# Filler matmuls at the end of each layer's tile loop, and per-block waits between the late sums' transposes and the next layer's feature matmuls

A Trainium2 kernel in raw Bass, reviewed for correctness before it was run.

## The reference

~~~python
import numpy as np
import jax
import jax.numpy as jnp
def _softmax(x, axis=-1):
    return jax.nn.softmax(x, axis=axis)
def _gelu(x):
    return jax.nn.gelu(x, approximate=True)
def _silu(x):
    return jax.nn.silu(x)
def _sigmoid(x):
    return jax.nn.sigmoid(x)
def _layernorm(x, axis=-1, eps=1e-05):
    m = jnp.mean(x, axis=axis, keepdims=True)
    v = jnp.var(x, axis=axis, keepdims=True)
    return (x - m) / jnp.sqrt(v + eps)
def _scatter_add(tgt, idx, src, axis=0):
    return tgt.at[idx].add(src)
def _segment_sum(src, seg, n):
    return jax.ops.segment_sum(src, seg, n)
kernel_name = 'mk_gnn_resnorm_d2_gnn_r32_673f43'
def setup_inputs(seed: int=0):
    np.random.seed(seed)
    _w = jnp.asarray
    def _rec_inputs():
        import jax
        import jax.numpy as jnp
        _gk = jax.random.key(seed)
        x = 0.5001 + 0.2887 * jax.random.normal(jax.random.fold_in(_gk, 1), (3125, 128), jnp.float32)
        _s = jax.random.randint(jax.random.fold_in(_gk, 2), (50000,), 0, 3125, jnp.int32)
        _d = jax.random.randint(jax.random.fold_in(_gk, 3), (50000,), 0, 3125, jnp.int32)
        _loop = jnp.arange(3125, dtype=jnp.int32)
        src = jnp.concatenate([_s, _d, _loop])
        dst = jnp.concatenate([_d, _s, _loop])
        _o = jnp.argsort(dst, stable=True)
        src = src[_o]
        dst = dst[_o]
        edge_type_9 = jax.random.randint(jax.random.fold_in(_gk, 12), (103125,), 0, 9, jnp.int32)
        return (x, src, dst, edge_type_9)
    x, src, dst, edge_type_9 = _rec_inputs()
    def _L0_gnn_setup():
        import jax, jax.numpy as jnp
        import numpy as np
        N_NODES = 50000
        HIDDEN = 128
        N_REL = 9
        N_LAYERS = 3
        N_EDGES = 18750
        key = jax.random.key(seed)
        k1, k2, k3, k4, k5 = jax.random.split(key, 5)
        edge_index = jax.random.randint(k1, (2, N_EDGES), 0, N_NODES, dtype=jnp.int64 if jax.config.jax_enable_x64 else jnp.int32)
        edge_type = jax.random.randint(k2, (N_EDGES,), 0, N_REL, dtype=edge_index.dtype)
        embeddings = jax.random.uniform(k3, (N_NODES, HIDDEN), dtype=jnp.float32)
        weights = jax.random.uniform(k4, (N_LAYERS, N_REL, HIDDEN, HIDDEN), dtype=jnp.float32)
        biases = jax.random.uniform(k5, (N_LAYERS, N_REL, HIDDEN), dtype=jnp.float32)
        return {'edge_index': edge_index, 'edge_type': edge_type, 'embeddings': embeddings, 'weights': weights, 'biases': biases}
    _L0_gnn_all = _L0_gnn_setup()
    _L0_gnn_in = {k: v for k, v in _L0_gnn_all.items() if k in ('weights', 'biases')}
    del _L0_gnn_all
    def _L1_gnn_setup():
        import jax, jax.numpy as jnp
        import numpy as np
        N_NODES = 1250
        N_EDGES = 20000
        D_FEAT = 128
        key = jax.random.key(seed)
        k1, k2, k3, k4 = jax.random.split(key, 4)
        x = jax.random.normal(k1, (N_NODES, D_FEAT), dtype=jnp.float32)
        beta = jax.random.uniform(k2, (1,), dtype=jnp.float32)
        row = jax.random.randint(k3, (N_EDGES,), 0, N_NODES)
        col = (row + 1 + jax.random.randint(k4, (N_EDGES,), 0, N_NODES - 1)) % N_NODES
        edge_index = jnp.stack([row, col]).astype(jnp.int64)
        return {'x': x, 'beta': beta, 'edge_index': edge_index}
    _L1_gnn_all = _L1_gnn_setup()
    _L1_gnn_in = {k: v for k, v in _L1_gnn_all.items() if k in ('beta',)}
    del _L1_gnn_all
    return {'x': x, 'src': src, 'dst': dst, 'edge_type_9': edge_type_9, 'L0_gnn_weights': _L0_gnn_in['weights'], 'L0_gnn_biases': _L0_gnn_in['biases'], 'L1_gnn_beta': _L1_gnn_in['beta']}
def reference(x, src, dst, edge_type_9, L0_gnn_weights, L0_gnn_biases, L1_gnn_beta):
    import jax
    import jax.numpy as jnp
    def _L0_gnn_ref(edge_index, edge_type, embeddings, weights, biases):
        import jax, jax.numpy as jnp
        import numpy as np
        N_NODES = 50000
        HIDDEN = 128
        N_REL = 9
        N_LAYERS = 3
        N_EDGES = 18750
        L = weights.shape[0]
        N = embeddings.shape[0]
        dest = edge_index[0]
        src = edge_index[1]
        out = embeddings
        for l in range(L):
            X = jnp.einsum('ne,ref->rnf', out, weights[l])
            msg = X[edge_type, src] + biases[l][edge_type]
            hidden = jax.ops.segment_sum(msg, dest, num_segments=N)
            if l + 1 < L:
                hidden = jax.nn.relu(hidden)
            out = hidden
        return out
    def _L1_gnn_ref(x, beta, edge_index):
        import jax, jax.numpy as jnp
        import numpy as np
        N_NODES = 1250
        N_EDGES = 20000
        D_FEAT = 128
        num_nodes = x.shape[0]
        row, col = (edge_index[0], edge_index[1])
        loop = jnp.arange(num_nodes, dtype=row.dtype)
        row = jnp.concatenate([row, loop])
        col = jnp.concatenate([col, loop])
        norm = jnp.linalg.norm(x, axis=1)
        alpha = jnp.sum(x[row] * x[col], axis=1) / (norm[row] * norm[col])
        alpha = alpha * beta[0]
        amax = jax.ops.segment_max(alpha, row, num_segments=num_nodes)
        alpha = jnp.exp(alpha - amax[row])
        denom = jax.ops.segment_sum(alpha, row, num_segments=num_nodes)
        alpha = alpha / denom[row]
        out = jax.ops.segment_sum(alpha[:, None] * x[col], row, num_segments=num_nodes)
        return out
    edge_index = jnp.stack([src, dst])
    x = _layernorm(x + _L0_gnn_ref(edge_index, edge_type_9, x, L0_gnn_weights, L0_gnn_biases), axis=-1)
    x = _layernorm(x + _L1_gnn_ref(x, L1_gnn_beta, edge_index), axis=-1)
    return x
_drawn_inputs = setup_inputs
def setup_inputs(seed=0):
    import zlib
    import numpy as np
    out = dict(_drawn_inputs(seed))
    spreads = {}
    factors = {}
    for name, (base, spread) in spreads.items():
        noise = np.random.default_rng([zlib.crc32(name.encode()), seed]).standard_normal(out[name].shape)
        drawn = base * np.exp(spread * noise) if base else spread * noise
        out[name] = jnp.asarray(drawn.astype(out[name].dtype))
    for name, factor in factors.items():
        out[name] = (out[name] * factor).astype(out[name].dtype)
    return out
~~~

## The kernel before

This version passed the check below.

Parts that the change does not touch are left out, as marked.

~~~python
from contextlib import ExitStack
import concourse.bass as bass
from concourse import mybir
F32 = mybir.dt.float32
BF16 = mybir.dt.bfloat16
F16 = mybir.dt.float16
I32 = mybir.dt.int32
I16 = mybir.dt.int16
ALU = mybir.AluOpType
ACT = mybir.ActivationFunctionType
AX = mybir.AxisListType
P = 128
U = 8
HALF = 4
RB = 102
GR = 62
BODY = 24
PAIRS = 8
SLOTS = 4
BIG = 1.0e30
EPS = 1e-05
X0 = 6
KR = 28
KS = 14
ROW_BIT = 15
DIGIT = 11
ROW = 12
WHOLE = 1023
def gnn_program(nc, x, src, dst, edge_type, weights, biases, beta, out):
    N, D = x.shape
    E = src.shape[0]
    L, R = weights.shape[0], weights.shape[1]
    NB = -(-N // P)
    NP = NB * P
    LAST = N - (NB - 1) * P
    RF = R * D
    ET = -(-E // (P * U)) * U
    FULL = E // ET
    REST = E - FULL * ET
    assert D == P and FULL == P - 1
    MB = -(-N // RB)
    NK = MB + 1
    PAD_ROW = MB * RB
    NT = -(-((E + MB * (P - 1)) // P) // BODY) * BODY
    TURNS = NT // BODY
    KW = NT + BODY
    GT = -(-E // P)
    LAP = MB - 1
    ROUNDS = GT // GR
    assert GT + LAP <= NT and ROUNDS * GR == GT and GR >= LAP + BODY and NT % PAIRS == 0 and PAIRS % SLOTS == 0
    SLOT_SHIFT = 16
    SLOT_MUL = -(-(1 << SLOT_SHIFT) // GR)
    assert GT * SLOT_MUL < 1 << 24 and all(t * SLOT_MUL >> SLOT_SHIFT == t // GR for t in range(GT))
    HN = -(-MB // SLOTS)
    TC = -(-NT // P)
    PW = P + 32
    SLO = [max(0, P * c - 32) for c in range(TC)]
    SHI = [min(GT, P * c + P) for c in range(TC)]
    assert LAP <= 32
    CP = 332
    EP = ET - CP
    HW = NT // 2
    ROW_SHIFT = 19
    ROW_MUL = -(-(1 << ROW_SHIFT) // RB)
    BLOCK_SHIFT = 10
    NINTH_SHIFT = 13
    NINTH_MUL = -(-(1 << NINTH_SHIFT) // R)
    JB = 5
    JOINT_MUL = -(-(1 << BLOCK_SHIFT) // JB)
    assert PAD_ROW * ROW_MUL < 1 << 24 and all(n * ROW_MUL >> ROW_SHIFT == n // RB for n in range(PAD_ROW + 1))
    assert all(n * NINTH_MUL >> NINTH_SHIFT == n // R for n in range(P % R * (R * NP // P) + P))
    assert all(b * JOINT_MUL >> BLOCK_SHIFT == b // JB for b in range(NB))
    assert CP <= REST and EP % KR == 0 and KR % KS == 0 and HW <= 512 and NT <= 1 << DIGIT
    assert BODY % PAIRS == 0 and BODY % U == 0 and U == 2 * SLOTS and ET <= KW and NT % SLOTS == 0
    assert R * NP < 1 << ROW_BIT and RB <= P and ROW_BIT + 7 <= 2 * DIGIT and NB % JB == 0 and PAD_ROW <= NP
    G3 = 3 * D
    XC = RF // G3
    XU = 5
    XB = 3
    XQ = NB * XC
    assert NB % XU == 0 and RF % G3 == 0
    XN = NB // XU
    BANKS = -(-NP // 512)
    assert BANKS == 7
    WIDTH = [min(512, NP - 512 * c) for c in range(BANKS)]
    EARLY = NB // XU - 1
    BLOCKS = [range(XU * k, XU * k + XU) for k in range(EARLY)]
    LATE_BLOCKS = range(XU * EARLY, NB)
    REACH = [P * XU * (k + 1) // RB + 1 if P * XU * (k + 1) % RB else P * XU * (k + 1) // RB for k in range(EARLY)]
    GROUPS = [range(REACH[k - 1] if k else 0, REACH[k]) for k in range(EARLY)]
    CUT = P * XU * EARLY // RB
    LATE_GROUPS, AGAIN_GROUPS = range(CUT, MB), range(0, CUT)
    AGAIN_BLOCKS = range(0, XU * EARLY)
    AT_TURN = [-(-(REACH[k] * NT // MB + BODY) // BODY) for k in range(EARLY)]
    PIECES = [1] * (NB - 1) + [XC]
    PAIR_BANKS, ALL_BANKS = (6, 7), (5, 6, 7)
    EARLY_STORES = [EARLY + PIECES[b] for b in LATE_BLOCKS]
    ALL_STORES = [EARLY + n for n in EARLY_STORES]
    assert AT_TURN[-1] < TURNS and all(a < b for a, b in zip(AT_TURN, AT_TURN[1:]))
    STORE_AT = {}
    for k in range(EARLY):
        for j, b in enumerate(BLOCKS[k]):
            STORE_AT[AT_TURN[k] * BODY + 12 + 2 * j] = b
    assert len(STORE_AT) == len(AGAIN_BLOCKS) and max(STORE_AT) < GT
    CG = NB // JB
    CW = JB * RB
    assert CG <= 8 - XB and CW <= 512 and SLOTS * D <= 512
    CB = 10
    CR = 5
    CTURNS = -(-NT // CB)
    CQ = CTURNS * CB
    QUIET = {TURNS * l + i for l in range(L) for i in (0, TURNS - 1)} - {0}
    CELLS_IN = [n for n in range(L * TURNS) if n not in QUIET]
    assert CTURNS <= len(CELLS_IN) and CELLS_IN[CTURNS - 1] < L * TURNS - 8
    CELLS_IN = {n: k for k, n in enumerate(CELLS_IN[0:CTURNS])}
    LAST_USE = NT - SLOTS
    assert GT + LAP <= LAST_USE
    assert CB % CR == 0 and CQ + CR < KW
    PARTS = [[] for _ in range(BODY)]
    for n in range(CG * CB):
        PARTS[n * BODY // (CG * CB)].append((n // CG, n % CG))
    BL = 3
    SC = BL * P
    CHUNKS = -(-NB // BL)
    SB = [min(BL, NB - BL * c) for c in range(CHUNKS)]
    SR = [min(P, MB * RB - P * (BL * c + n - 1)) for c, n in enumerate(SB)]
    SW = [P * (n - 1) + w for n, w in zip(SB, SR)]
    SK = CHUNKS * NB
    JL = 5
    SLICES = SK // JL
    VW = D + 1
    assert NB % JL == 0 and SC <= 512 and BL * VW <= 512 and SR[-1] >= LAST
    assert all(w == P for w in SR[:-1]) and SB[-1] == 1
    TO_TURN, TO_TOP, TO_SHIFT, LEAD = 2, 3, 5, NB + 7
    TO_PV, TO_OUT = LEAD + 2, LEAD + 4
    RING = 38
    assert RING >= TO_PV + 2
    table = nc.dram_tensor("scattered_edges", (P * NT, 1), I32, kind="Internal").ap()
    xts = [nc.dram_tensor("x_of_type", (R * NP, D), F32, kind="Internal").ap()]
    xts += [nc.dram_tensor(f"x_of_type_in_layer{l}", (R * NP, D), F32, kind="Internal").ap() for l in range(1, L)]
    counts = nc.dram_tensor("edge_counts", (NB, P, NP), F32, kind="Internal").ap()
    absent = nc.dram_tensor("edge_absent", (NB, P, NP), BF16, kind="Internal").ap()
    with ExitStack() as ctx:
        def sb(name, shape, dt=F32):
            return ctx.enter_context(nc.sbuf_tensor(name, shape, dt))
        def sem(name):
            return ctx.enter_context(nc.semaphore(name))
        nodes = sb("nodes", [P, NB, D + 1])
        wsb = sb("wsb", [P, L * R, D])
        bias = sb("bias", [P, L * RF])
        hB = sb("hB", [P, NP])
        ident = sb("ident", [P, P])
        negi = sb("negi", [P, P], BF16)
        diag = sb("diag", [P, 3 * P], BF16)
        zerob = sb("zerob", [P, 512], BF16)
        ones = sb("ones", [P, P])
        iota_w = sb("iota_w", [P, RB])
        steps_down = sb("steps_down", [P, CG * P], F16)
        x0st = sb("x0st", [P, X0 - 2, 3 * D])
        arrays = sb("arrays", [P, 9, KW])
        gix, b7, tab = (arrays[:, n, :].bitcast(I32) for n in (0, 2, 3))
        rowf, wide, blk, key1, key2 = (arrays[:, n, :] for n in (1, 4, 5, 6, 7))
        blkt = arrays[:, 8, :].bitcast(I32)
        endcol = sb("endcol", [P, 1])
        basecol = sb("basecol", [P, 1])
        ends = sb("ends", [P, MB], I32)
        betab = sb("betab", [P, 1])
        big = sb("big", [P, 1])
        oh = sb("oh", [P, U, P])
        sm = sb("sm", [P, 11, NK])
        smi = sb("smi", [P, 3, NK], I32)
        number = sb("number", [P, TC])
        tilecol = sb("tilecol", [P, TC])
        shiftcol = sb("shiftcol", [P, 1])
        stats = sb("stats", [P, NB, 6])
        mv = sb("mv", [P, NB, 2])
        top = sb("top", [P, NB])
        rden = sb("rden", [P, NB])
        overrun = sb("overrun", [P, EARLY + 1])
        again_made = sb("again_made", [P, 2], I32)
        REGION = 26900
        region = sb("region", [P, REGION])
        used = [0]
        def part(words, dt=F32):
            a = region[:, used[0]:used[0] + words]
            used[0] += words
            assert used[0] <= REGION, used[0]
            return a if dt == F32 else a.bitcast(dt)
        HALF_ET = ET // 2
        RAISE = float(1 << 17)
# ... lines 191 to 208 left out
        HALF_TURNS = CTURNS // 2
# ... lines 210 to 254 left out
        ps = ctx.enter_context(nc.psum_tensor("ps", [P, 8, 512], F32))
# ... lines 256 to 279 left out
        s_srt = sem("s_srt")
        s_feat = sem("s_feat")
        s_tn = sem("s_tn")
        s_xm = sem("s_xm")
# ... lines 284 to 321 left out
        UNITS, CONSTANTS, BIAS_PARTS = 15, 21, 33
# ... lines 323 to 345 left out
        def _(dve):
# ... lines 347 to 359 left out
            step(nc_.memset(typei[:, REST:ET], 0), "cleared")
            nc_.memset(zerob[:, :], 0.0)
            nc_.memset(nodes[:, :, D:VW], 1.0)
            nc_.memset(big[:, :], BIG)
# ... lines 364 to 371 left out
            H = 2 * NK
# ... lines 373 to 386 left out
            nc_.tensor_scalar(smi[:, 0, :], smi[:, 0, :], P - 1, None, ALU.bitwise_and)
            step(nc_.tensor_scalar(tot, tot, 1.0, None, ALU.min))
            step(nc_.tensor_tensor(til, smi[:, 1, :], smi[:, 2, :], ALU.subtract))
            step(nc_.tensor_tensor(til, til, tot, ALU.mult))
# ... lines 391 to 399 left out
            step(nc_.tensor_copy(base_h[0:H, :], digit_i[0:H, :]), "bases")
            step(nc_.tensor_scalar(posi, posi, float(MB - 1), -float(RB), ALU.min, ALU.mult))
            step(nc_.tensor_tensor(posi, srci, posi, ALU.add))
            step(nc_.scalar_tensor_tensor(out=word, in0=dsti, scalar=float(R), in1=typei,
# ... lines 404 to 407 left out
            def place(lo, n, first):
                for b in range(NK):
# ... lines 410 to 412 left out
                    if b < 2:
                        nc_.tensor_copy(a, made).then_inc(s_bm, 1)
                    else:
                        dve.wait_ge(s_bm, k - 1)
                        nc_.tensor_tensor(a, a, made, ALU.max).then_inc(s_bm, 1)
# ... lines 418 to 436 left out
            for k in range(EARLY):
                ins = nc_.tensor_scalar(overrun[:, k:k + 1], te[:, REACH[k] - 1:REACH[k]], float(AT_TURN[k] * BODY), None, ALU.is_gt)
            step(ins)
            step(nc_.tensor_reduce(overrun[:, EARLY:EARLY + 1], overrun[:, 0:EARLY], AX.X, ALU.max))
# ... lines 441 to 458 left out
            def plan(k):
# ... lines 460 to 475 left out
                elif k == 7:
                    step(nc_.tensor_scalar(tile_i, tile, float(GT - 1), None, ALU.min))
                elif k == 8:
                    step(nc_.tensor_scalar(lap, tile_i, float(SLOT_MUL), None, ALU.mult))
# ... lines 480 to 486 left out
                elif k == 12:
                    nc_.tensor_scalar(tile_due, tile_i.rearrange("p (k n u) -> p k n u", u=SLOTS, n=PAIRS // SLOTS)[:, :, :, SLOTS - 1],
                                      1.0, None, ALU.add)
                else:
                    c = k - 13
                    w = min(P, NT - P * c)
                    nc_.tensor_scalar(pick[0:w, c, 0:SHI[c] - SLO[c]], iota_s[0:w, SLO[c]:SHI[c]], tilecol[0:w, c:c + 1],
                                      None, ALU.is_equal)
            MIDWAY = range(8, 8 + 2 * (13 + TC), 2)
# ... lines 496 to 537 left out
            step(nc_.tensor_scalar(g, g, (1 << ROW_BIT) - 1, None, ALU.bitwise_and))
            step(nc_.tensor_scalar(g, g, float(R * NP - 1), None, ALU.min))
            nc_.tensor_copy(rowf[:, NT:KW], rowf[:, 0:BODY])
            step(nc_.tensor_scalar(v, g, 7, None, ALU.arith_shift_right))
            step(nc_.tensor_scalar(w, g, P - 1, None, ALU.bitwise_and))
# ... lines 543 to 551 left out
            step(nc_.scalar_tensor_tensor(out=key2[:, 0:NT], in0=v, scalar=float(RB), in1=rowf[:, 0:NT],
                                          op0=ALU.mult, op1=ALU.add))
            step(nc_.tensor_scalar(wide[:, 0:NT], rowf[:, 0:NT], 0.0, 10000.0, ALU.min, ALU.mult))
            step(nc_.tensor_tensor(key2[:, 0:NT], key2[:, 0:NT], wide[:, 0:NT], ALU.add))
            step(nc_.tensor_scalar(wide[:, 0:NT], rowf[:, 0:NT], RB - 0.5, 10000.0, ALU.is_gt, ALU.mult))
# ... lines 557 to 565 left out
            def take_tiles(l, i):
                first, cells = NT * l, CELLS_IN.get(TURNS * l + i)
                for u in range(min(BODY, LAST_USE - i * BODY)):
                    n, t = divmod(u, SLOTS)
                    if t == 0:
                        bs = sums_at(i * (BODY // SLOTS) + n)
                        dve.wait_ge(s_used, (first + i * BODY + u) // SLOTS + 1)
                    if i * BODY + u + U < NT:
                        one_hot(first + i * BODY + u + U)
                    for q, c in PARTS[u] if cells is not None else ():
                        if c == 1:
                            dve.wait_ge(s_ct, cells * CB + q + 1)
                            cell_hots(cells * CB + q + CR - 1)
                    dve.wait_ge(s_add, i * BODY + (first + u + 2 * SLOTS))
                    h = hn[0:RB, bass.ds(bs[t], D)]
                    nc_.tensor_tensor(h, h, ps[0:RB, 6 + n % 2, t * D:(t + 1) * D],
                                      ALU.add).then_inc(s_add, 1 if i * BODY + u < LAST_USE - 1 else 1 + NT - LAST_USE)
            turned, made, stored = [0], [0], [0] * XU
            def take_turned(groups, banks, relu=True):
                for j, g in enumerate(range(groups[0], groups[-1] + 1, SLOTS)):
                    lo, hi = g * RB, min(g + SLOTS, groups[-1] + 1) * RB
                    dve.wait_ge(s_tn, turned[0] + 1)
                    summed = ps[:, banks[j % len(banks)], 0:hi - lo]
                    if relu:
                        ins = nc_.tensor_scalar(hB[:, lo:hi], summed, 0.0, None, ALU.max)
                    else:
                        ins = nc_.tensor_copy(hB[:, lo:hi], summed)
                    ins.then_inc(s_feat, 1)
                    turned[0] += 1
            def take_made(l, blocks, banks, clear=False):
                for j, (b, c) in enumerate((b, c) for b in blocks for c in range(XC)):
                    u = b % XU
                    if c == 0:
# ... lines 599 to 601 left out
                    dve.wait_ge(s_xm, made[0] + 1)
                    nc_.tensor_tensor(xst[:, u, c * G3:(c + 1) * G3], ps[:, banks[j % len(banks)], 0:G3],
                                      bias[:, l * RF + c * G3:l * RF + (c + 1) * G3], ALU.add).then_inc(s_xe, 1)
                    made[0] += 1
                    if clear and c == 1:
                        n = b - blocks[0]
                        ins = nc_.memset(hn[0:RB, n * MB * D // len(blocks):(n + 1) * MB * D // len(blocks)], 0.0)
                if clear:
                    step(ins)
            for l in range(L):
                if l:
                    take_turned(LATE_GROUPS, ALL_BANKS)
                    take_made(l, LATE_BLOCKS, ALL_BANKS)
                    for u in range(U):
                        one_hot(NT * l + u)
                    take_turned(AGAIN_GROUPS, ALL_BANKS)
                    take_made(l, AGAIN_BLOCKS, ALL_BANKS, clear=True)
                    load_lanes(l)
                for i in range(0, TURNS):
                    if l < L - 1 and i in AT_TURN:
                        k = AT_TURN.index(i)
                        take_turned(GROUPS[k], PAIR_BANKS)
                        take_made(l + 1, BLOCKS[k], PAIR_BANKS)
                    take_tiles(l, i)
            take_turned(range(MB), ALL_BANKS, relu=False)
            def moments(z, b):
                return nc_.bn_stats(stats[:, b, :], z[:, b, 0:D])
# ... lines 629 to 633 left out
            for b in range(0, NB, 4):
                n = min(4, NB - b)
                dve.wait_ge(s_t, T0 + b // 4 + 1)
                ins = nc_.tensor_tensor(nodes[:, b:b + n, 0:D], nodes[:, b:b + n, 0:D],
                                        ps[:, b // 4, 0:n * P].rearrange("p (b d) -> p b d", b=n), ALU.add)
            step(ins, "added")
            for b in range(NB):
                ins = moments(nodes, b)
# ... lines 642 to 659 left out
            def keep_max(a):
# ... lines 661 to 664 left out
                if j == 0:
                    nc_.tensor_copy(best, ring[:, a % RING, 0:w]).then_inc(s_mx, 1)
                else:
                    dve.wait_ge(s_mx, a)
                    nc_.tensor_tensor(best, best, ring[:, a % RING, 0:w], ALU.max).then_inc(s_mx, 1)
            def find_top(c):
                n, w = SB[c], SR[c]
                wide_ = P if n > 1 else w
                dve.wait_ge(s_tr, c + 1)
                step(nc_.tensor_reduce(top[0:w, BL * c:BL * c + n],
# ... lines 675 to 686 left out
            def weighted(b):
# ... lines 688 to 693 left out
                nc_.scalar_tensor_tensor(out=e, in0=e, scalar=1.0, in1=ct[:, k % 3, j % JL, 0:SW[c]],
                                         op0=ALU.min, op1=ALU.mult).then_inc(s_bw, 1)
            outs = [0]
            def sums_of(c):
                return ps[0:SR[c], 4 + c % 2, 0:SB[c] * VW].rearrange("p (t w) -> p t w", w=VW)
            def finish(c, part_):
# ... lines 700 to 718 left out
                elif part_ == 3:
                    for t in range(n):
                        ins = nc_.bn_aggr(mv[0:w, b0 + t, :], stats[0:w, b0 + t, :])
                else:
                    ins = nc_.tensor_scalar(mv[:, 0:b0 + n, 1], mv[:, 0:b0 + n, 1], EPS, None, ALU.add)
                    marks["var2"] = steps[0] + 1
# ... lines 725 to 727 left out
            FULL_C = CHUNKS - 1
            for i in range(SK + LEAD + 1):
# ... lines 730 to 738 left out
                c, o = divmod(i - NB - TO_OUT, NB)
                if 0 <= c < FULL_C and o < (5 if c == FULL_C - 1 else 4):
                    finish(c, o)
            def normed(b, w=P):
                return nc_.tensor_scalar(fin[0:w, b, :], fin[0:w, b, :], mv[0:w, b, 0:1], mv[0:w, b, 1:2],
                                         ALU.subtract, ALU.mult)
            NF = BL * FULL_C
# ... lines 746 to 769 left out
        def _(sp):
# ... lines 771 to 812 left out
            for l in range(1, L):
                for b in LATE_BLOCKS:
                    store(l, b)
                for b in AGAIN_BLOCKS:
# ... lines 817 to 835 left out
            for k in range(3):
                load_absent(k)
            sp.wait_ge(s_d, marks["added"])
            for k in range(3):
                load_counts(k)
# ... lines 841 to 846 left out
            for i in range(XN):
                sp.wait_ge(s_res, i + 1)
                lo, hi = i * XU, min((i + 1) * XU, NB - 1)
                sp.dma_start(out[lo * P:hi * P, :].rearrange("(b p) d -> p b d", p=P),
                             fin[:, lo:hi, :]).then_inc(s_out, 16)
# ... lines 852 to 854 left out
        def _(pool):
# ... lines 856 to 915 left out
            for l in range(L):
                if l == 0:
                    for u in range(X0):
                        pool.wait_ge(s_x0d[u], 16 * (-(-(NB * XC - u) // X0)))
                else:
                    for u in range(XU):
                        reg_wait(pool, s_xd[u], again + 16 * (ALL_STORES[u] * (l - 1) + EARLY_STORES[u]))
# ... lines 923 to 931 left out
        def _(pe):
# ... lines 933 to 941 left out
            def bucket(lo, n, b, k):
                if b == 0:
                    pe.wait_ge(s_d, marks["bases"])
                if k >= 2:
                    pe.wait_ge(s_bm, k - 1)
                pe.matmul(ps[:, b % 2, 0:n], ltri_up[:, :], eq[:, b, lo:lo + n], start=True, stop=False)
                pe.matmul(ps[:, b % 2, 0:n], choose[0:2 * NK, b, :], base_h[0:2 * NK, lo:lo + n],
                          start=False, stop=True).then_inc(s_bk, 1)
            def turn_nodes(c):
                if c >= 2:
                    pe.wait_ge(s_x0c, c - 1)
                for b in range(4 * c, min(4 * c + 4, NB)):
                    mm = pe.transpose(ps[:, 2 + c % 2, (b % 4) * P:(b % 4 + 1) * P], nodes[:, b, 0:D], ident[:, :])
                mm.then_inc(s_x0t, 1)
            def first_x(q):
# ... lines 957 to 963 left out
                pe.matmul(ps[:, 4 + q % 4, 0:G3], ones_3[0:3 * NK, :], bias_t[0:3 * NK, c * G3:(c + 1) * G3],
                          start=True, stop=False)
                pe.matmul(ps[:, 4 + q % 4, 0:G3], hB[:, b * P:(b + 1) * P],
                          wsb[:, 3 * c:3 * c + 3, :].rearrange("p r d -> p (r d)"),
                          start=False, stop=True).then_inc(s_x0m, 1)
            for b in range(NK):
                bucket(0, CP, b, b)
# ... lines 971 to 988 left out
            for c in range(TC):
                w = min(P, NT - P * c)
                mm = pe.matmul(ps[0:w, 4, HW + c:HW + c + 1], past_t[0:MB - 1, P * c:P * c + w], shiftcol[0:MB - 1, 0:1],
                               start=True, stop=True)
            mm.then_inc(s_t, 1)
            def turn(source, ready=None):
                for b in range(NB):
                    if ready and b % 4 == 0:
                        ready(b // 4)
                    mm = pe.transpose(ps[:, b // 4, (b % 4) * P:(b % 4 + 1) * P], source(b), ident[:, :])
                    if b % 4 == 3 or b == NB - 1:
                        mm.then_inc(s_t, 1)
            pe.wait_ge(s_bm, 2 * NK)
            for c in range(4):
                pe.matmul(ps[:, c, :], zerob[:, 0:P], zerob[:, :], start=True, stop=False,
                          skip_group_check=True)
            for t in range(EP):
                k = t % KR
                pe.wait_ge(s_scaled, t + 1)
                pe.wait_ge(s_cell, t + 1)
                for d in range(2):
                    for n in range(2):
                        mm = pe.matmul(ps[:, 2 * d + n, 0:HW], oh_q[:, k, d, :],
                                       oh_s[:, k, n * HW:(n + 1) * HW], start=False, stop=False,
                                       skip_group_check=True)
                if t % KS == KS - 1:
                    mm.then_inc(s_put, 1)
            for n in range(2):
                pe.matmul(ps[:, 4 + n, :], zerob[:, 0:P], zerob[:, :], start=True, stop=False, skip_group_check=True)
            pe.wait_ge(s_d, marks["words"])
            for c in range(TC):
                w = min(P, NT - P * c)
                mm = pe.transpose(ps[0:w, 6 + c // 4, c % 4 * P:(c % 4 + 1) * P], wide[:, P * c:P * c + w], ident[:, :])
                if c % 4 == 3 or c == TC - 1:
                    mm.then_inc(s_wt, 1)
            for c in range(TC):
                w = min(P, NT - P * c)
                if c % 4 == 0:
                    pe.wait_ge(s_wc, c // 4 + 1)
                for lo, hi in ((SLO[c], min(SHI[c], 512)), (max(SLO[c], 512), SHI[c])):
                    if lo < hi:
                        mm = pe.matmul(ps[:, 4 + lo // 512, lo % 512:lo % 512 + hi - lo], wordt[0:w, P * c:P * c + P],
                                       pick[0:w, c, lo - SLO[c]:hi - SLO[c]], start=False, stop=False,
                                       skip_group_check=True)
            mm.then_inc(s_pt, 1)
            pe.wait_ge(s_d, marks["rows"])
            for c in range(CG):
                pe.matmul(ps[:, c, 0:CW], zerob[:, 0:P], zerob[:, 0:CW], start=True, stop=False,
                          skip_group_check=True)
            pe.matmul(ps[:, 0, 0:RB], diag[:, P:2 * P], diag[:, P:P + RB], start=False, stop=False,
                      skip_group_check=True)
            def use_tiles(l, i):
                first, cells = NT * l, CELLS_IN.get(TURNS * l + i)
                for u in range(min(BODY, LAST_USE - i * BODY)):
                    n, t = divmod(u, SLOTS)
                    if u % PAIRS == 0:
                        at, due = steps_at((i * BODY + u) // PAIRS)
                    if cells is not None and u == 0:
                        ready = banks_at(cells)
                    if t == 0:
                        reg_wait(pe, s_seq, (due[u % PAIRS // SLOTS] & WHOLE) + GT * l)
                        pe.wait_ge(s_oh, i * (BODY // SLOTS) + (first // SLOTS + n + 1))
                        pe.wait_ge(s_add, i * BODY + (first + u + SLOTS))
                    mm = pe.matmul(ps[0:RB, 6 + n % 2, t * D:(t + 1) * D], oh[:, u % U, 0:RB], grow[:, bass.ds(at[u % PAIRS], D)],
                                   start=True, stop=True)
                    if t == SLOTS - 1:
                        mm.then_inc(s_used, 1 if i * BODY + u < LAST_USE - 1 else 1 + (NT - LAST_USE) // SLOTS)
                    for q, c in PARTS[u] if cells is not None else ():
                        k = cells * CB + q
                        if c == 0:
                            pe.wait_ge(s_co, k + 1)
                            reg_wait(pe, s_cz, ready[q] & WHOLE)
                        mm = pe.matmul(ps[:, c, 0:CW], cl[:, q % CR, c * P:(c + 1) * P], cr[:, q % CR, :],
                                       start=False, stop=False, skip_group_check=True)
                        if c == CG - 1:
                            mm.then_inc(s_ct, 1)
            def turn_steps():
                for b in range(CG):
                    mm = pe.transpose(ps[:, 5, RB + b * P // 2:RB + (b + 1) * P // 2].bitcast(BF16),
                                      steps_down[:, b * P:(b + 1) * P].bitcast(BF16), diag[:, P:2 * P])
                mm.then_inc(s_ln, 1)
            turn_steps()
            turned, made = [0], [0]
            def turn_sums(groups, banks, added):
                pe.wait_ge(s_add, added + 2 * SLOTS)
                if made[0]:
                    pe.wait_ge(s_xe, made[0])
                first = turned[0]
                for j, lo in enumerate(range(groups[0], groups[-1] + 1, SLOTS)):
                    if j >= len(banks):
                        pe.wait_ge(s_feat, first + j - len(banks) + 1)
                    for t, b in enumerate(range(lo, min(lo + SLOTS, groups[-1] + 1))):
                        mm = pe.transpose(ps[:, banks[j % len(banks)], t * RB:(t + 1) * RB], hn[0:RB, b * D:(b + 1) * D],
                                          ident[0:RB, 0:RB])
                    mm.then_inc(s_tn, 1)
                    turned[0] += 1
                pe.wait_ge(s_feat, turned[0])
            def make_x(l, blocks, banks):
                first = made[0]
                for j, (b, c) in enumerate((b, c) for b in blocks for c in range(XC)):
                    if j >= len(banks):
                        pe.wait_ge(s_xe, first + j - len(banks) + 1)
                    pe.matmul(ps[:, banks[j % len(banks)], 0:G3], hB[:, b * P:(b + 1) * P],
                              wsb[:, l * R + 3 * c:l * R + 3 * c + 3, :].rearrange("p r d -> p (r d)"),
                              start=True, stop=True).then_inc(s_xm, 1)
                    made[0] += 1
            for l in range(L):
                if l:
                    turn_sums(LATE_GROUPS, ALL_BANKS, NT * l)
                    make_x(l, LATE_BLOCKS, ALL_BANKS)
                    turn_sums(AGAIN_GROUPS, ALL_BANKS, NT * l)
                    make_x(l, AGAIN_BLOCKS, ALL_BANKS)
                    pe.wait_ge(s_xe, made[0])
                    turn_steps()
                for i in range(0, TURNS):
                    if l < L - 1 and i in AT_TURN:
                        k = AT_TURN.index(i)
                        turn_sums(GROUPS[k], PAIR_BANKS, NT * l + i * BODY)
                        make_x(l + 1, BLOCKS[k], PAIR_BANKS)
                        pe.wait_ge(s_xe, made[0])
                    use_tiles(l, i)
            pe.wait_ge(s_cz, CG + CG * MB)
            turn_sums(range(MB), ALL_BANKS, NT * L)
            turn(lambda b: hB[:, b * P:(b + 1) * P])
            pe.wait_ge(s_d, marks["added"])
            turn(lambda b: unit[:, b, :], lambda c: pe.wait_ge(s_un, min(XN, (4 * c + 3) // XU + 1)))
            def scores(a):
                c, j = divmod(a, NB)
                k, w = a // JL, SW[c]
                if c == 0:
                    pe.wait_ge(s_bt, (P * j + P - 1) // 512 + 1)
                elif a == NB:
                    pe.wait_ge(s_bt, BANKS)
                if 1 <= a < 4:
                    pe.wait_ge(s_ut, a + 1)
                if a >= 4:
                    pe.wait_ge(s_ev, a - 3)
                pe.matmul(ps[:, a % 4, 0:w], hA[:, j * P:(j + 1) * P], hB[:, SC * c:SC * c + w], start=True, stop=False)
                if a % JL == 0:
                    pe.wait_ge(s_mk[k % 3], 16 * (k // 3 + 1))
                pe.matmul(ps[:, a % 4, 0:w], negi[:, :], mk[:, k % 3, j % JL, 0:w],
                          start=False, stop=True).then_inc(s_pa, 1)
            def turn_max(c):
                w = SR[c]
                pe.wait_ge(s_mx, NB * (c + 1))
                for t in range(SB[c]):
                    mm = pe.transpose(ps[0:w, 6, t * P:(t + 1) * P], run[:, c % 2, t * P:t * P + w], ident[:, :])
                mm.then_inc(s_tr, 1)
            def spread_max(c):
                pe.wait_ge(s_dg, c + 1)
                pe.matmul(ps[:, 7, 0:SW[c]], ones[0:SR[c], :], spread[0:SR[c], 0:SW[c]],
                          start=True, stop=True).then_inc(s_rp, 1)
            def weigh(b):
                c, j = divmod(b, NB)
                w = SR[c]
                if j == 0:
                    if c >= 2:
                        pe.wait_ge(s_oe, c - 1)
                    pe.matmul(ps[0:w, 4 + c % 2, 0:SB[c] * VW], zerob[:, 0:w], zerob[:, 0:SB[c] * VW],
                              start=True, stop=False, skip_group_check=True)
                pe.wait_ge(s_bw, b + 1)
                for t in range(SB[c]):
                    mm = pe.matmul(ps[0:w, 4 + c % 2, t * VW:(t + 1) * VW], ring[:, b % RING, t * P:t * P + w],
                                   nodes[:, j, :], start=False, stop=(j == NB - 1), skip_group_check=True)
                mm.then_inc(s_bv, 1)
            for i in range(SK + TO_PV):
                if i < SK:
                    scores(i)
                c, o = divmod(i - NB, NB)
                if 0 <= c < CHUNKS and o == TO_TURN:
                    turn_max(c)
                if 0 <= c < CHUNKS and o == TO_SHIFT:
                    spread_max(c)
                if i >= TO_PV:
                    weigh(i - TO_PV)
        @block.scalar
        def _(act):
            def copy_turned(c):
                act.wait_ge(s_x0t, c + 1)
                n = min(4, NB - 4 * c)
                act.copy(hB[:, 4 * c * P:(4 * c + n) * P], ps[:, 2 + c % 2, 0:n * P]).then_inc(s_x0c, 1)
            copy_turned(0)
# ... lines 1171 to 1186 left out
            for n in range(2):
                act.wait_ge(s_wt, n + 1)
                m = min(512, NT // P * P - 512 * n)
                ins = act.copy(wordt[:, 512 * n:512 * n + m], ps[:, 6 + n, 0:m])
                if 512 * n + m < NT and n:
# ... lines 1192 to 1194 left out
            def refill(c, b):
# ... lines 1196 to 1200 left out
                for lo, hi in runs:
                    ins = act.copy(ps[:, c, (lo - c * JB) * RB:(hi - c * JB) * RB], zerob[:, 0:(hi - lo) * RB])
                for j in own:
                    ins = act.copy(ps[:, c, (j - c * JB) * RB:(j - c * JB + 1) * RB], diag[:, at[j]:at[j] + RB])
                ins.then_inc(s_cz, 1)
            for b in range(MB):
# ... lines 1207 to 1210 left out
                for c in range(CG):
                    act.copy(stage[:, CW * c:CW * (c + 1)], ps[:, c, 0:CW]).then_inc(s_cc, 1)
                    act.wait_ge(s_cc, CG * b + c + 1)
                    if b + 1 < MB:
                        refill(c, b + 1)
                    else:
                        act.sem_inc(s_cz, 1)
                act.activation(mkst, stage, ACT.Relu, bias=big[:, 0:1], scale=-BIG).then_inc(s_cm, 1)
# ... lines 1219 to 1253 left out
            NF = BL * (CHUNKS - 1)
# ... lines 1255 to 1258 left out
_INS = ['x', 'src', 'dst', 'edge_type_9', 'L0_gnn_weights', 'L0_gnn_biases', 'L1_gnn_beta']
def kernel(**inputs):
# ... lines 1261 to 1263 left out
    from concourse.bass_utils import run_bass_kernel_spmd as _run
    nc = _bacc.Bacc("TRN2", target_bir_lowering=False, num_devices=1)
    arrays, args = {}, []
    for name in _INS:
        a = _np.ascontiguousarray(inputs[name])
        arrays[f"in_{name}_dram"] = a
        args.append(nc.dram_tensor(f"in_{name}_dram", a.shape, _mybir.dt.from_np(a.dtype), kind="ExternalInput").ap())
    n, d = inputs['x'].shape
    args.append(nc.dram_tensor("out_0_dram", (n, d), _mybir.dt.float32, kind="ExternalOutput").ap())
# ... lines 1273 to 1276 left out
~~~

## The change

The change shortens the hand-over from one relational layer to the next. Zero-valued bf16 matmuls into bank 5 follow the last four tile groups of each layer, so that TensorE stays busy and its clock stays up while it waits for the final sums. For the late groups, the single wait for all turned sums is dropped. `make_x` instead waits, block by block, only for those batches of `hB` that cover the block, so the first matmuls start sooner.

~~~diff
--- before.py
+++ after.py
@@ -113,8 +113,9 @@
     CELLS_IN = [n for n in range(L * TURNS) if n not in QUIET]
     assert CTURNS <= len(CELLS_IN) and CELLS_IN[CTURNS - 1] < L * TURNS - 8
     CELLS_IN = {n: k for k, n in enumerate(CELLS_IN[0:CTURNS])}
     LAST_USE = NT - SLOTS
+    WARM_AT, WARM_LAST, WARM_FROM = 14, 5, TURNS * BODY - 4 * SLOTS - 1
     assert GT + LAP <= LAST_USE
     assert CB % CR == 0 and CQ + CR < KW
     PARTS = [[] for _ in range(BODY)]
     for n in range(CG * CB):
@@ -1052,8 +1053,11 @@
                     mm = pe.matmul(ps[0:RB, 6 + n % 2, t * D:(t + 1) * D], oh[:, u % U, 0:RB], grow[:, bass.ds(at[u % PAIRS], D)],
                                    start=True, stop=True)
                     if t == SLOTS - 1:
                         mm.then_inc(s_used, 1 if i * BODY + u < LAST_USE - 1 else 1 + (NT - LAST_USE) // SLOTS)
+                        if i * BODY + u >= WARM_FROM:
+                            for _ in range(WARM_AT if i * BODY + u < LAST_USE - 1 else WARM_LAST):
+                                pe.matmul(ps[:, 5, :], zerob[:, 0:P], zerob[:, :], start=True, stop=True)
                     for q, c in PARTS[u] if cells is not None else ():
                         k = cells * CB + q
                         if c == 0:
                             pe.wait_ge(s_co, k + 1)
@@ -1068,9 +1072,9 @@
                                       steps_down[:, b * P:(b + 1) * P].bitcast(BF16), diag[:, P:2 * P])
                 mm.then_inc(s_ln, 1)
             turn_steps()
             turned, made = [0], [0]
-            def turn_sums(groups, banks, added):
+            def turn_sums(groups, banks, added, all_kept=True):
                 pe.wait_ge(s_add, added + 2 * SLOTS)
                 if made[0]:
                     pe.wait_ge(s_xe, made[0])
                 first = turned[0]
@@ -1081,22 +1085,27 @@
                         mm = pe.transpose(ps[:, banks[j % len(banks)], t * RB:(t + 1) * RB], hn[0:RB, b * D:(b + 1) * D],
                                           ident[0:RB, 0:RB])
                     mm.then_inc(s_tn, 1)
                     turned[0] += 1
-                pe.wait_ge(s_feat, turned[0])
-            def make_x(l, blocks, banks):
+                if all_kept:
+                    pe.wait_ge(s_feat, turned[0])
+            def make_x(l, blocks, banks, groups=None):
                 first = made[0]
                 for j, (b, c) in enumerate((b, c) for b in blocks for c in range(XC)):
+                    if groups and c == 0:
+                        batches = -(-len(groups) // SLOTS)
+                        seen = -(-(P * (b + 1) - groups[0] * RB) // (SLOTS * RB))
+                        pe.wait_ge(s_feat, turned[0] - batches + min(batches, seen))
                     if j >= len(banks):
                         pe.wait_ge(s_xe, first + j - len(banks) + 1)
                     pe.matmul(ps[:, banks[j % len(banks)], 0:G3], hB[:, b * P:(b + 1) * P],
                               wsb[:, l * R + 3 * c:l * R + 3 * c + 3, :].rearrange("p r d -> p (r d)"),
                               start=True, stop=True).then_inc(s_xm, 1)
                     made[0] += 1
             for l in range(L):
                 if l:
-                    turn_sums(LATE_GROUPS, ALL_BANKS, NT * l)
-                    make_x(l, LATE_BLOCKS, ALL_BANKS)
+                    turn_sums(LATE_GROUPS, ALL_BANKS, NT * l, all_kept=False)
+                    make_x(l, LATE_BLOCKS, ALL_BANKS, LATE_GROUPS)
                     turn_sums(AGAIN_GROUPS, ALL_BANKS, NT * l)
                     make_x(l, AGAIN_BLOCKS, ALL_BANKS)
                     pe.wait_ge(s_xe, made[0])
                     turn_steps()
~~~

## The check

The check is the build for the chip, then a run in the instruction-level simulator with its race detector on. The run must end, and the outputs must be finite and agree with the reference within bounds. The ways it can end:

A. it passes
B. a data race: two accesses to the same memory (SBUF, PSUM or DRAM) that nothing orders, a PSUM bank conflict among them
C. a semaphore race: a wait that different increments can meet, or an increment or clear that is not ordered with a wait and can change what the wait sees
D. deadlock or hang: instructions wait on each other for ever, whether the build finds the cycle, the simulator stops, or the run times out
E. NaN or inf turns up in an output or on the way
F. wrong values: finite, but they differ from the reference by more than the check allows
G. a read of memory that was never written or still holds another tile's data, or an access out of bounds
H. the build refuses the kernel: no space, an operand or instruction that the hardware rules do not allow, or a check of the builder such as low-precision accumulation
I. the chip stops the program with an error

## The review, before the run

**Sizes.** N=3125 gives NB=25, MB=31, NT=840, TURNS=35, LAST_USE=836 and XC=3. EARLY=4, CUT=2560//102=25, `LATE_GROUPS`=25..30 and `LATE_BLOCKS`=20..24. `ALL_BANKS`=(5, 6, 7).

**PSUM banks at the late hand-over (highest risk).** `turn_sums(LATE_GROUPS, ALL_BANKS, NT * l, all_kept=False)` makes two batches. Groups 25..28 go to bank 5 and groups 29..30 go to bank 6, columns 0:204. VectorE reads them in `take_turned`, with one `s_feat` increment per batch.

The removed `pe.wait_ge(s_feat, turned[0])` did two jobs. It guaranteed that `hB` was filled, and that both banks had been read out before `make_x` wrote them. The replacement covers only the first job.

Values of the new wait:
- Block 20: ceil((2688-2550)/408)=1.
- Block 21: ceil(266/408)=1.
- Block 22: ceil(394/408)=1.
- Block 23: ceil(522/408)=2.
- Block 24: ceil(650/408)=2.

Trace of `make_x`:
- j=0 (b=20, c=0) waits for batch 0 and writes bank 5, whose reader is that batch. This is safe.
- j=1 (b=20, c=1) writes `ps[:, 6, 0:384]`. The `s_feat` wait is under `c == 0`, and the `s_xe` wait starts at j=3, so it has no new wait.
- VectorE's read of `ps[:, 6, 0:204]` for batch 1 comes after the `s_feat` increment that released PE.

Nothing orders that read before the j=1 write. The first wait that names batch 1 is at block 23, which is j=9. The j=3 wait on `s_xe` comes two matmuls too late. j=2 writes bank 7, which no late batch uses.

The fp32 j=0 matmul over 384 columns probably outlasts the 204-column VectorE read, so the values may come out right. That is timing, not ordering. The Trainium skill's PSUM page says two engines on one bank and quadrant must be kept apart by a semaphore. This happens at l=1 and again at l=2.

**Bank 5 during the filler matmuls.** They run after positions 823, 827, 831 and 835 (14, 14, 14 and 5 matmuls) and write all 512 columns. `turn_steps` leaves lane numbers in bank 5 from column RB on. Columns 0:RB are left free for something RB wide, probably the lanes that `one_hot` compares against; its body is not shown.

`cell_hots` is absent from turn 34 through `QUIET`. `one_hot`, however, still runs up to position 831, for tiles up to 839. At position 820 PE knows only `s_add` >= first+824, which means adds up to tile 815. If `one_hot` reads bank 5, the fillers race with it and zero its lanes. Before the change, bank 5 was rewritten only after `turn_sums` had waited for the whole layer's adds.

**Checked and safe.**
- `s_used` stays on the real matmul ahead of the fillers, so its counts are unchanged.
- `hB` data: batch 0 covers columns 2550..2957, which holds blocks 20..22; blocks 23 and 24 wait for both batches.
- The later `turn_sums(AGAIN_GROUPS, …)` waits for `s_xe` on every late block, so its bank reuse is ordered.
- `AGAIN_GROUPS` keeps the full `s_feat` wait, and so do the mid-layer calls on `PAIR_BANKS`.
- Deadlock: the new waits ask for 1 or 2 batches that VectorE delivers without needing any `s_xm`.
- Operands: `zerob` is bf16, already cleared and already used as a matmul operand. A 512-column fp32 output fills one bank exactly.
- Accumulation groups: fillers clear bits in bank 5 only, and the open cell sums sit in banks 0..4.
- Filler after filler on one bank stays in PE order, and zeros times zeros add no NaN.

**Least trust:** the j=1 matmul of `make_x(l, LATE_BLOCKS, ALL_BANKS, LATE_GROUPS)` into bank 6, followed by the fillers in bank 5.

Chances: A 8%, B 82%, C 2%, D 1%, E 1%, F 3%, G 1%, H 1%, I 1%.

Forecast: B.

## The result

The version failed with a data race.

~~~text
PsumBankConflict: PSUM bank conflict (core 0): PE WRITE(ps) and the earlier DVE READ(ps) both use PSUM bank 6, partitions 0-31, and nothing orders them: the earlier instruction is DVE instruction #3610 and engine PE is only synchronized with DVE instructions through #3609. Two engines may not access one 2048-byte PSUM bank within the same 32-partition quadrant at the same time, reads included and whether or not their bytes overlap (here partitions 0-127 on DVE and 0-127 on PE): the bank is one single-ported RAM per partition and the hardware does not arbitrate. On trn2 the NEFF runs to completion and NRT reports TRAINIUM_NC_ERROR_TYPE_PSUM_COLLISION (NRT_EXEC_COMPLETED_WITH_ERR, code 1004), a colliding read can return corrupted data and a colliding Activation or DVE write is mostly dropped; measured for every pairing of a PE write, an Activation read or write and a DVE read or write in one block, clean across quadrants and across banks. Order the two with a semaphore wait, or put them on different banks. (neuron-cc's scheduler fences such pairs, in a pass concourse does not run; Tile serializes the accesses to each PSUM bank.)
Prior Instruction I-10611 : DVE TensorScalarPtr wait:S[s_tn]>=10 out=[dt.float32@hB_set+2958:[[3200, 128], [1, 204]]] in=[dt.float32@ps_set+3072:[[4096, 128], [1, 204]], 0] op0=AluOpType.max reverse0=False op1=AluOpType.bypass reverse1=False apply_transpose=False is_tensor_scalar_addr=False is_scalar_tensor_tensor=False is_tensor_tensor_scan=False negate_second_output=False  update:S[s_feat]++1
Current Instruction I-61826 :  PE Matmult out=[dt.float32@ps_set+3072:[[4096, 128], [1, 384]]] in=[dt.float32@wsb_set+1536:[[3456, 128], [1, 384]], dt.float32@hB_set+2560:[[3200, 128], [1, 128]]] start_tensor_calc=True stop_tensor_calc=True tile_size=(128, 128) tile_position=(0, 0)  update:S[s_xm]++1
~~~

## The repair

A later version passed the same check. Against the failing version:

~~~diff
--- before.py
+++ after.py
@@ -606,19 +606,19 @@
                     made[0] += 1
                     if clear and c == 1:
                         n = b - blocks[0]
                         ins = nc_.memset(hn[0:RB, n * MB * D // len(blocks):(n + 1) * MB * D // len(blocks)], 0.0)
                 if clear:
                     step(ins)
             for l in range(L):
                 if l:
                     take_turned(LATE_GROUPS, ALL_BANKS)
-                    take_made(l, LATE_BLOCKS, ALL_BANKS)
+                    take_made(l, LATE_BLOCKS, (7, 5, 6))
                     for u in range(U):
                         one_hot(NT * l + u)
                     take_turned(AGAIN_GROUPS, ALL_BANKS)
                     take_made(l, AGAIN_BLOCKS, ALL_BANKS, clear=True)
                     load_lanes(l)
                 for i in range(0, TURNS):
                     if l < L - 1 and i in AT_TURN:
                         k = AT_TURN.index(i)
                         take_turned(GROUPS[k], PAIR_BANKS)
@@ -1089,28 +1089,30 @@
                 if all_kept:
                     pe.wait_ge(s_feat, turned[0])
             def make_x(l, blocks, banks, groups=None):
                 first = made[0]
                 for j, (b, c) in enumerate((b, c) for b in blocks for c in range(XC)):
                     if groups and c == 0:
                         batches = -(-len(groups) // SLOTS)
                         seen = -(-(P * (b + 1) - groups[0] * RB) // (SLOTS * RB))
                         pe.wait_ge(s_feat, turned[0] - batches + min(batches, seen))
+                    if groups and j == 2:
+                        pe.wait_ge(s_feat, turned[0])
                     if j >= len(banks):
                         pe.wait_ge(s_xe, first + j - len(banks) + 1)
                     pe.matmul(ps[:, banks[j % len(banks)], 0:G3], hB[:, b * P:(b + 1) * P],
                               wsb[:, l * R + 3 * c:l * R + 3 * c + 3, :].rearrange("p r d -> p (r d)"),
                               start=True, stop=True).then_inc(s_xm, 1)
                     made[0] += 1
             for l in range(L):
                 if l:
                     turn_sums(LATE_GROUPS, ALL_BANKS, NT * l, all_kept=False)
-                    make_x(l, LATE_BLOCKS, ALL_BANKS, LATE_GROUPS)
+                    make_x(l, LATE_BLOCKS, (7, 5, 6), LATE_GROUPS)
                     turn_sums(AGAIN_GROUPS, ALL_BANKS, NT * l)
                     make_x(l, AGAIN_BLOCKS, ALL_BANKS)
                     pe.wait_ge(s_xe, made[0])
                     turn_steps()
                 for i in range(0, TURNS):
                     if l < L - 1 and i in AT_TURN:
                         k = AT_TURN.index(i)
                         turn_sums(GROUPS[k], PAIR_BANKS, NT * l + i * BODY)
                         make_x(l + 1, BLOCKS[k], PAIR_BANKS)
~~~

## Which parts matter

Each of these was run through the same check:

- only the part of the repair at lines 615 to 615 (from `take_made(l, LATE_BLOCKS, ALL_BANKS)`) of the failing version: failed with a data race, as before
- only the part of the repair at lines 1098 to 1098 (from `if j >= len(banks):`) of the failing version: failed with a data race, as before
- only the part of the repair at lines 1107 to 1107 (from `make_x(l, LATE_BLOCKS, ALL_BANKS, LATE_GROUPS)`) of the failing version: failed with a data race, as before
- the repair without its part at lines 615 to 615 (from `take_made(l, LATE_BLOCKS, ALL_BANKS)`) of the failing version: failed with a data race ("PsumBankConflict: PSUM bank conflict (core 0): DVE READ(ps) and the earlier PE WRITE(ps) both use PSUM bank 5, partitions 0-31, and nothing orders them: the earlier instruction is PE instruction #4992 and engine DVE is only synchronized with PE instructions through #4991. Two engines may not access one 2048-byte PSUM bank within the same 32-partition quadrant at the same time, reads included and whether or not their bytes overlap (here partitions 0-127 on PE and 0-127 on DVE): the bank is one single-ported RAM per partition and the hardware does not arbi")
- the repair without its part at lines 1098 to 1098 (from `if j >= len(banks):`) of the failing version: failed with a data race, as before
- the repair without its part at lines 1107 to 1107 (from `make_x(l, LATE_BLOCKS, ALL_BANKS, LATE_GROUPS)`) of the failing version: failed with a data race, as before

## Why

**The fault.** Before the change, `turn_sums` ended with `pe.wait_ge(s_feat, turned[0])`. That wait covered two things: `hB` was filled, and VectorE had finished reading the banks that held the transposed sums. With `all_kept=False` it is skipped. The wait in `make_x` that replaces it counts only the batches whose `hB` columns a block needs.

**The order of events.**
- The late groups are 25..30, so there are two batches. Groups 25..28 go to bank 5 and groups 29..30 to bank 6, columns 0:204.
- The early groups of layer 0 make 8 batches (7, 6, 6 and 7 groups, two batches each). The late batches are therefore numbers 9 and 10.
- For block 20, `seen` is ceil(138/408) = 1, so PE waits for batch 9 only.
- j=0 writes bank 5, whose reader that wait names.
- j=1 has c=1, so the `groups and c == 0` wait is skipped. It also has j < 3, so there is no `s_xe` wait. It writes `ps[:, 6, 0:384]`.

**The message shows this pair.** The DVE instruction waits for `S[s_tn]>=10` and reads `ps_set+3072`, which is 6·512, so bank 6. It writes 204 columns at `hB_set+2958`, which is 29·102. The PE instruction reads `wsb_set+1536`, which is 12·128; index 12 is `l * R + 3 * c` for l=1, c=1. It also reads `hB_set+2560`, which is block 20. So it is j=1 of the late `make_x` in layer 1. "Only synchronized with DVE instructions through #3609" fits a wait satisfied by batch 9, with batch 10 as #3610.

`hB` itself is not at fault: block 20 reads columns 2560..2687, and batch 10 writes from 2958.

**The repair.** It has three parts, and the runs show that all three are needed.
- `make_x(l, LATE_BLOCKS, (7, 5, 6), LATE_GROUPS)` sends j=0 to bank 7, which no late batch uses, and j=1 to bank 5, already covered by block 20's wait. Without this part, j=1 still writes bank 6, and the run fails.
- `if groups and j == 2: pe.wait_ge(s_feat, turned[0])` orders the first write of bank 6 after batch 10's read. Without it, j=2 meets the same unfinished read, and the run fails. Added alone, it comes one matmul too late, because j=1 is still on bank 6.
- `take_made(l, LATE_BLOCKS, (7, 5, 6))` makes VectorE read the banks PE now writes. Without it, VectorE reads bank 5 for j=0 while PE's j=1 write there is unordered. That run reported a conflict on bank 5, one PE instruction beyond what DVE had waited for.

This is a cure. The wait is on the semaphore that the bank 6 read itself increments. Bank 7's earlier tile reads are ordered by `pe.wait_ge(s_add, added + 2 * SLOTS)`. After j=2 the later per-block `s_feat` waits are already met, so only j=0 and j=1 keep the early start.

A smaller repair would keep `ALL_BANKS` and place the full `s_feat` wait at j == 1 (not run). It would give up one early matmul.

**Not involved.** The filler matmuls and the `WARM_*` constants are unchanged in the repaired version, which passed.

**Not settled.** Layer 2 runs the same code, but the check stopped at layer 1. Whether the read and the write actually overlap in time is not shown.

## On a chip

It could do harm on a chip: the Trainium skill's page "PSUM — Partial Sum Buffer" says the hardware does not arbitrate a TensorE write against a VectorE read in one bank and quadrant, that the run ends with status 1004, and that the colliding read mostly returns wrong data. Here that read fills `hB` from column 2958, so blocks 23 and 24 of the next layer's features could be wrong. Whether the two would meet in time on a chip is not shown by any run.

## The review in hindsight

The forecast was right, and the named instruction was the one reported. The deciding step was asking what the removed `pe.wait_ge(s_feat, turned[0])` had protected: "The replacement covers only the first job." Following j=0, 1, 2 through the banks then showed that j=1 on bank 6 has neither the `c == 0` wait nor the `s_xe` wait.

Two remarks were weaker. The place of least trust also took in "the fillers in bank 5". The repaired version keeps those fillers unchanged and passed, so that suspicion was not borne out; it rested on what `one_hot` reads, and its body is left out above.

The remark that the j=0 matmul "probably outlasts the 204-column VectorE read" was a guess with no timing worked out. The review rightly did not rest the forecast on it.

## What to carry to other kernels

When a wait is narrowed or removed, list everything it ordered: the data it announced, and also the buffers it showed to be free again. A wait computed from the data a step needs may not protect the PSUM bank the step writes, so follow the bank rotation index by index through the first lap, before the rotation's own reuse wait begins. If the bank order is changed on the producer, change it on the consumer in the same edit; the runs with only one side changed raced as well.
